# A change to a kernel

A Trainium2 kernel in raw Bass. Each change is traced through the code before it is run; then its result is given, and at the end why.

## The inputs

From the reference program:

~~~python
kernel_name = 'mk_prb_d2_jaxref_r8_4ac153'
~~~

The reference program's inputs, by name, type and shape:

~~~text
L0_attn_x: float32 [4, 512, 128]
L0_attn_w_qkv: float32 [128, 384]
L0_attn_w_out: float32 [128, 128]
L0_attn_b_out: float32 [128]
L0_ffn_ln1_g: float32 [128]
L0_ffn_ln1_b: float32 [128]
L0_ffn_ln2_g: float32 [128]
L0_ffn_ln2_b: float32 [128]
L0_ffn_Wq: float32 [128, 128]
L0_ffn_bq: float32 [128]
L0_ffn_Wk: float32 [128, 128]
L0_ffn_bk: float32 [128]
L0_ffn_Wv: float32 [128, 128]
L0_ffn_bv: float32 [128]
L0_ffn_Wo: float32 [128, 128]
L0_ffn_bo: float32 [128]
L0_ffn_Wr: float32 [128, 8]
L0_ffn_br: float32 [8]
L0_ffn_e_w1: float32 [8, 128, 512]
L0_ffn_e_b1: float32 [8, 512]
L0_ffn_e_w2: float32 [8, 512, 128]
L0_ffn_e_b2: float32 [8, 128]
L1_attn_W_query: float32 [16, 128, 8]
L1_attn_W_key: float32 [16, 128, 8]
L1_attn_W_val: float32 [16, 128, 8]
L1_attn_W_out: float32 [16, 8, 128]
L1_ffn_router_w: float32 [128, 8]
L1_ffn_w_in: float32 [8, 128, 128]
L1_ffn_b_in: float32 [8, 128]
L1_ffn_w_out: float32 [8, 128, 128]
L1_ffn_b_out: float32 [8, 128]
~~~

## The kernel

This version passes the check below. Parts that the changes do not touch are left out, as marked.

~~~python
from contextlib import ExitStack
import concourse.bass as bass
from concourse import mybir
F32 = mybir.dt.float32
BF16 = mybir.dt.bfloat16
ALU = mybir.AluOpType
ACT = mybir.ActivationFunctionType
AX_X = mybir.AxisListType.X
P = 128
TILES = 4
HEADS, HD = 16, 8
QUADS, QH = 4, 4
EXPERTS = 8
EPS = 1e-5
SCALE = float(HD) ** -0.5
WORK_BANKS = 3
PARTS = 3
MAX_ROW = 96
SUM_COL = 8
MASKED = -1e30
PER = 2048
CAUSAL = (True, True, False)
COL_G1, COL_B1, COL_G2, COL_B2, COL_BQ, COL_BK, COL_EB1 = range(7)
COL_BIN = COL_EB1 + 4 * EXPERTS
N_COLS = COL_BIN + EXPERTS
ROW_BOUT, ROW_BO, ROW_BV, ROW_BR = 0, P, 2 * P, 3 * P
N_ROW = 3 * P + EXPERTS
SLOT = {(1, 0): 0, (1, 1): 1, (0, 0): 2, (0, 1): 0, (2, 0): 1, (2, 1): 2}
COST = {"max": 3, "expert_in": 17, "expert_out": 17, "scores": 5, "values": 9, "project": 9, "turn": 5,
        "heads_turn": 4, "heads_back": 4, "out_project": 9, "route": 2, "route_turn": 4, "route_bias": 9}
def spread(main, extra):
    out, done, total, n = [], 0, sum(COST.get(step[0][0], 0) for step in main), 0
    for step in main:
        while n < len(extra) and done * len(extra) >= total * (n + 0.5):
            out += [extra[n]] if extra[n] else []
            n += 1
        out.append(step)
        done += COST.get(step[0][0], 0)
    return out + [step for step in extra[n:] if step]
def now(*steps):
    return [(step, False) for step in steps]
def ahead(*steps):
    return [(step, True) for step in steps]
def maxima(u, g, of=now):
    return of(*(("max", u, g, i, k) for i in range(TILES) for k in range(len(max_chunks(u, i)))))
def window(u, g, of, before=None, early=(), extra=(), late=()):
    steps = []
    for j in range(TILES):
        for k in range(len(score_pairs(u, j))):
            steps += of(("scores", u, g, j, k))
            if k == 0 and j == 0 and before:
                steps += before
            if k == 0 and j:
                steps += of(("values", u, g, j - 1))
            if k == 0 and j == 1:
                steps += early
    return spread(steps, list(extra)) + list(late)
def plans():
    def rest(u, g, of):
        return of(("values", u, g, TILES - 1))
    def turn(u, g, of=now):
        return of(("max_turn", u, g))
    def heads(u, g, of=now):
        return of(("heads_turn", u, g))
    def projection(u):
        return (("project", u, 0), ("project", u, 1), ("project", u, 2), ("parts", u))
    def stack(u, half):
        return tuple(("stack", u, half, n) for n in range(PARTS))
# ... lines 69 to 72 left out
    def take(count):
        out = []
        for _ in range(count):
            out.append(stream.pop(0))
            for entry in turns:
                entry[1] -= 1
            (_, u, g, i, k), is_ahead = out[-1]
            if i == TILES - 1 and k == len(max_chunks(u, i)) - 1:
                turns.append([turn(u, g, ahead if is_ahead else now), 2])
            while turns and turns[0][1] == 0:
                out += turns.pop(0)[0]
        return out
    def due():
        out = [step for entry in turns for step in entry[0]]
        turns.clear()
        return out
# ... lines 89 to 133 left out
    p += window(2, 2, now, rest(2, 1, now), early=heads(2, 1) + ahead(*stack(1, 1)), extra=take(16))
    p += window(2, 3, now, rest(2, 2, now), early=heads(2, 2), extra=take(12), late=rest(2, 3, now) + take(2))
    p += heads(2, 3) + take(len(stream)) + now(("heads_back", 2)) + due() + now(("out_project", 2), ("store",))
    return ([step for step, is_ahead in p if is_ahead], [step for step, _ in p],
            [step for step, is_ahead in p if not is_ahead])
def score_pairs(u, j):
    width = P * (TILES - j) if CAUSAL[u] else P * TILES
    per_bank = {P: 4, 2 * P: 2}.get(width, 1)
    heads = min(QH, 2 * per_bank)
    return [(list(range(c, c + heads)), width, per_bank) for c in range(0, QH, heads)]
def max_chunks(u, i):
    keys = P * (i + 1) if CAUSAL[u] else P * TILES
    per_bank = {P: 4, 2 * P: 2}.get(keys, 1)
    return [(list(range(c, c + per_bank)), keys) for c in range(0, QH, per_bank)]
class Signal:
    def __init__(self, nc, ctx, name, step=1, first=PER, each=PER):
        self.sem = ctx.enter_context(nc.semaphore(name))
        self.step, self.n, self.first, self.each = step, 0, first, each
    def count(self):
        self.n += self.step
        return self.n
class Counts:
    def __init__(self, eng, name, signals):
        self.eng, self.k = eng, 0
        self.kinds = sorted({(sig.first, sig.each) for sig in signals})
        self.registers = [eng.alloc_register(f"{name}_count{i}") for i in range(6)]
    def begin(self, number, owned):
        self.base = {(first, each): first * min(number, 1) + each * max(number - 1, 0) for first, each in self.kinds}
        self.number, self.looped = number + 1, False
        for sig in owned:
            sig.n = 0
    def begin_looped(self, b, owned):
        self.base = {(first, each): self.eng.snap(b * each + first) for first, each in self.kinds}
        self.number, self.looped = self.eng.snap(b + 2), True
        for sig in owned:
            sig.n = 0
    def at(self, sig, n):
        base = self.base[sig.first, sig.each]
        if not self.looped:
            return base + n
        register = self.registers[self.k % len(self.registers)]
        self.k += 1
        self.eng.reg_add(register, base, n)
        return register
# ... lines 178 to 186 left out
        self.slot, self.slot_before = {}, {}
# ... lines 188 to 193 left out
        self.landed = {}
        n_act = n_pool = 0
        for step in plan:
# ... lines 197 to 212 left out
        fills = {}
# ... lines 214 to 216 left out
        for step in plan:
# ... lines 218 to 253 left out
    def before(self, a, b):
        return a in self.place and self.place[a] < self.place[b]
def build(nc, x, proj, w_expert_in, w_expert_out, w_in, w_out, routers, cols, row, expert_bias, out):
    BATCH = x.shape[0]
    first_pass, middle_pass, last_pass = (Pass(plan) for plan in plans())
    ctx = ExitStack()
    with ctx:
        def sb(name, shape, dt=F32):
            return ctx.enter_context(nc.sbuf_tensor(name, shape, dt))
        signals = []
        def signal(name, counts_in=None, step=1):
            first, each = (counts_in(first_pass), counts_in(middle_pass)) if counts_in else (PER, PER)
            signals.append(Signal(nc, ctx, name, step, first, each))
            return signals[-1]
        projs = sb("projs", [P, 3, 4, P])
        ew1 = sb("ew1", [P, EXPERTS, 4, P])
        ew2 = sb("ew2", [P, EXPERTS, 4, P])
        win = sb("win", [P, EXPERTS, P])
        wout = sb("wout", [P, EXPERTS, P])
        router = sb("router", [P, 2, EXPERTS])
        col = sb("col", [P, N_COLS])
        rows = sb("rows", [P, N_ROW])
        ebias = sb("ebias", [EXPERTS, 2, P])
        ident = sb("ident", [P, P])
        ident16 = sb("ident16", [P, P], BF16)
        mask_qk = sb("mask_qk", [P, P], BF16)
        mask_kq = sb("mask_kq", [P, P], BF16)
# ... lines 281 to 290 left out
        q_stack = [sb(f"q_stack{s}", [P, HEADS // 2, TILES * P], BF16) for s in range(3)]
        k_stack = [sb(f"k_stack{s}", [P, HEADS // 2, TILES * P], BF16) for s in range(3)]
        v_ones = [sb(f"v_ones{u}", [P, TILES, HEADS, 32]) for u in range(3)]
        part = [sb(f"part{u}", [P, 2, PARTS, TILES * P], BF16) for u in range(3)]
# ... lines 295 to 304 left out
        stats = sb("stats", [P, TILES, 6])
# ... lines 306 to 317 left out
        psum = ctx.enter_context(nc.psum_tensor("psum", [P, 8, 512], F32))
        pair_bank = [psum[:, 0:2, :], psum[:, 2:4, :]]
        sum_bank = psum[:, 4, :]
        work_bank = [psum[:, 5 + n, :] for n in range(WORK_BANKS)]
        loaded = ctx.enter_context(nc.semaphore("loaded"))
        experts_loaded = ctx.enter_context(nc.semaphore("experts_loaded"))
        made = ctx.enter_context(nc.semaphore("made"))
        cleared = ctx.enter_context(nc.semaphore("cleared"))
        arrived = {e: ctx.enter_context(nc.semaphore(f"arrived_{e}")) for e in ("pe", "act", "dve", "pool", "sp")}
        passed = {e: ctx.enter_context(nc.semaphore(f"passed_{e}")) for e in arrived}
        work_full = signal("work_full")
        pair_full = signal("pair_full")
        values_done = signal("values_done")
        vector_done = signal("vector_done")
        probs_ready = signal("probs_ready")
        scalar_done = signal("scalar_done")
        gpsimd_done = signal("gpsimd_done")
        def fills(slot):
            return lambda ps: 16 * PARTS * sum(SLOT[step[1:3]] == slot for step in ps.landed)
        x_landed = signal("x_landed", lambda ps: 16 * (("load",) in ps.place), 16)
        q_landed = [signal(f"q_landed{slot}", fills(slot), 16) for slot in range(3)]
        k_landed = [signal(f"k_landed{slot}", fills(slot), 16) for slot in range(3)]
        max_landed = [signal("max_landed0", lambda ps: 16 * ((len(ps.max_quads) + 1) // 2), 16),
                      signal("max_landed1", lambda ps: 16 * (len(ps.max_quads) // 2), 16)]
        stored = signal("stored", lambda ps: 16 * (("store",) in ps.place), 16)
        N_LOADS, N_EXPERT_LOADS = 5, 4
        N_MADE, N_CLEARED = 9, 10
        STACK_DMAS = PARTS * PARTS
        block = ctx.enter_context(nc.Block())
        @block.vector
        def _(eng):
            U32 = mybir.dt.uint32
            for slot in (2, 0):
                for stack in (q_stack[slot], k_stack[slot]):
                    eng.memset(stack[64:P, :, :].bitcast(U32), 0).then_inc(cleared, 1)
            for u in range(3):
                eng.memset(v_ones[u][:, :, :, :], 0.0).then_inc(cleared, 1)
            eng.wait_ge(cleared, 7)
            for u in range(3):
                eng.memset(v_ones[u][:, :, :, SUM_COL:SUM_COL + 1], 1.0)
            for slot in (2, 0):
                eng.memset(k_stack[slot][MAX_ROW:MAX_ROW + PARTS, :, :].bitcast(U32), 0x3F803F80).then_inc(cleared, 1)
            eng.memset(minus_half[:, :], -0.5)
            for e in range(EXPERTS):
                eng.memset(rank[:, :, e:e + 1], float(EXPERTS - e))
            eng.wait_ge(loaded, 16 * N_LOADS)
            eng.wait_ge(made, N_MADE)
            eng.tensor_copy(ident16[:, :], ident[:, :]).then_inc(cleared, 1)
            counts = Counts(eng, "dve", signals)
            at = counts.at
            owned = (vector_done,)
            def run(ps, b):
                def bank(step):
                    eng.wait_ge(work_full.sem, at(work_full, ps.work[step] + 1))
                    return work_bank[ps.bank[step]]
                for step in ps.plan:
                    kind = step[0]
                    if kind == "stats":
                        what = step[1]
                        src = {"x": x_in, "h": xn, "a": a_sum, "y": acc}[what]
                        if what == "x":
                            eng.wait_ge(x_landed.sem, at(x_landed, 16))
                        eng.wait_ge(vector_done.sem, at(vector_done, vector_done.n))
                        for t in range(TILES):
                            eng.bn_stats(stats[:, t, :], src[:, t, :]).then_inc(vector_done.sem, 1)
                            n = vector_done.count()
                        eng.wait_ge(vector_done.sem, at(vector_done, n))
# ... lines 385 to 406 left out
                    elif kind == "turn":
                        src = bank(step)
                        if step[1] in ("x", "y"):
                            eng.tensor_copy(xT[:, :], src).then_inc(vector_done.sem, 1)
                            n = vector_done.count()
                        else:
                            g = COL_G1 if step[1] == "h" else COL_G2
                            eng.tensor_scalar(hT[:, :], src, col[:, g:g + 1], col[:, g + 1:g + 2],
                                              ALU.mult, ALU.add).then_inc(vector_done.sem, 1)
                            n = vector_done.count()
                        ps.work_freed[step] = n
                        ps.dve[step] = n
                    elif kind == "project" and step[2] < 2:
                        _, u, k = step
                        src = bank(step)
                        if u == 1:
                            c = (COL_BQ, COL_BK)[k]
                            eng.tensor_scalar(part[u][:, k, 0, :], src, col[:, c:c + 1], None, ALU.add).then_inc(vector_done.sem, 1)
                            n = vector_done.count()
                        else:
# ... lines 427 to 437 left out
                        else:
                            eng.tensor_tensor(rest[:, k, :], src, part[u][:, k, 0, :], ALU.subtract).then_inc(vector_done.sem, 1)
                            n = vector_done.count()
                        ps.work_freed[step] = n
                        ps.dve[step] = n
                    elif kind == "project":
                        u = step[1]
                        if ps.before(("values", u, QUADS - 1, TILES - 1), step):
                            eng.wait_ge(values_done.sem, at(values_done, ps.done["values", u, QUADS - 1, TILES - 1]))
                        v = bank(step).rearrange("p (t h c) -> p t h c", t=TILES, h=HEADS)
                        if u == 1:
                            bv = rows[:, ROW_BV:ROW_BV + P].rearrange("p (h c) -> p h c", h=HEADS)
                            for t in range(TILES):
                                eng.tensor_tensor(v_ones[u][:, t, :, 0:HD], v[:, t], bv, ALU.add).then_inc(vector_done.sem, 1)
                                n = vector_done.count()
                        else:
                            for t in range(TILES):
                                eng.tensor_copy(v_ones[u][:, t, :, 0:HD], v[:, t]).then_inc(vector_done.sem, 1)
                                n = vector_done.count()
                        ps.work_freed[step] = n
# ... lines 458 to 531 left out
                        def wide(t):
                            return t[:, :].unsqueeze(2).to_broadcast([P, TILES, EXPERTS])
# ... lines 534 to 635 left out
                eng.sem_inc(passed["dve"], 1)
                eng.wait_ge(arrived["sp"], counts.number)
                eng.sem_inc(passed["dve"], 1)
            counts.begin(0, owned)
# ... lines 640 to 644 left out
            run(last_pass, BATCH - 1)
        @block.scalar
        def _(eng):
            eng.wait_ge(loaded, 16 * N_LOADS)
            counts = Counts(eng, "act", signals)
            at = counts.at
            owned = (scalar_done, probs_ready)
            def run(ps, b):
                for step in ps.plan:
                    kind = step[0]
                    if kind == "project" and step[2] < 2:
                        _, u, k = step
                        eng.wait_ge(vector_done.sem, at(vector_done, ps.dve[step]))
                        eng.activation(part[u][:, k, 1, :], rest[:, k, :], ACT.Copy).then_inc(scalar_done.sem, 1)
                        assert scalar_done.count() == ps.act[step]
                    elif kind == "scores":
# ... lines 661 to 711 left out
                eng.sem_inc(passed["act"], 1)
                eng.wait_ge(arrived["sp"], counts.number)
                eng.sem_inc(passed["act"], 1)
            counts.begin(0, owned)
# ... lines 716 to 720 left out
            run(last_pass, BATCH - 1)
        @block.tensor
        def _(eng):
            eng.wait_ge(loaded, 16 * N_LOADS)
            eng.wait_ge(made, N_MADE)
            eng.wait_ge(cleared, N_CLEARED)
            counts = Counts(eng, "pe", signals)
            at = counts.at
            owned = (work_full, pair_full, values_done)
            def run(ps, b):
                def bank(step):
                    if ps.bank_before[step]:
                        eng.wait_ge(vector_done.sem, at(vector_done, ps.work_freed[ps.bank_before[step]]))
                    return work_bank[ps.bank[step]]
                def pair(step):
                    n = ps.pair[step]
                    if n >= 2:
                        eng.wait_ge(probs_ready.sem, at(probs_ready, n - 1))
                    return pair_bank[n % 2]
                for step in ps.plan:
                    kind = step[0]
                    if kind == "turn":
                        src = hn if step[1] in ("h", "a") else xn
                        eng.wait_ge(vector_done.sem, at(vector_done, ps.dve["norm", step[1]]))
                        dst = bank(step)
                        for t in range(TILES):
                            ins = eng.transpose(dst[:, t * P:(t + 1) * P], src[:, t, :], ident[:, :])
                        ins.then_inc(work_full.sem, 1)
                        work_full.count()
                    elif kind == "project":
                        _, u, k = step
                        src = hT if u == 1 else xT
                        eng.wait_ge(vector_done.sem, at(vector_done, ps.dve["turn", ("x", "h", "y")[u]]))
                        dst = bank(step)
                        if k < 2:
                            ins = eng.matmul(dst, projs[:, u, k, :], src[:, :], start=True, stop=True)
# ... lines 757 to 762 left out
                    elif kind == "max":
                        _, u, g, i, k = step
                        slot = SLOT[u, g // 2]
                        if (g % 2, i, k) == (0, 0, 0) and ps.before(("stack", u, g // 2, PARTS - 1), step):
                            n = 16 * STACK_DMAS * ps.landed["stack", u, g // 2, PARTS - 1]
                            eng.wait_ge(q_landed[slot].sem, at(q_landed[slot], n))
                            eng.wait_ge(k_landed[slot].sem, at(k_landed[slot], n))
                        hs, keys = max_chunks(u, i)[k]
                        dst = bank(step)
                        for c, h in enumerate(hs):
# ... lines 773 to 851 left out
                        eng.wait_ge(vector_done.sem, at(vector_done, ps.dve["turn", "a" if step[1] == 0 else "y"]))
# ... lines 853 to 918 left out
            run(last_pass, BATCH - 1)
        @block.gpsimd
        def _(eng):
            eng.memset(ident[:, :], 0.0).then_inc(made, 1)
            eng.memset(mask_qk[:, :], 0.0).then_inc(made, 1)
            eng.memset(mask_kq[:, :], 0.0).then_inc(made, 1)
            for n, stack in enumerate((q_stack[1], k_stack[1])):
                eng.wait_ge(made, 3 + n)
                eng.memset(stack[64:P, :, :].bitcast(mybir.dt.uint32), 0).then_inc(made, 1)
            eng.wait_ge(made, 5)
            eng.memset(k_stack[1][MAX_ROW:MAX_ROW + PARTS, :, :].bitcast(mybir.dt.uint32), 0x3F803F80)\
               .then_inc(made, 1)
            eng.wait_ge(made, 6)
            eng.affine_select(out=ident[:, :], in_=ident[:, :], compare_op=ALU.not_equal, fill=1.0, base=0,
                              pattern=[[-1, P]], channel_multiplier=1).then_inc(made, 1)
            eng.affine_select(out=mask_qk[:, :], in_=mask_qk[:, :], compare_op=ALU.is_ge, fill=MASKED, base=0,
                              pattern=[[-1, P]], channel_multiplier=1).then_inc(made, 1)
            eng.affine_select(out=mask_kq[:, :], in_=mask_kq[:, :], compare_op=ALU.is_ge, fill=MASKED, base=0,
                              pattern=[[1, P]], channel_multiplier=-1).then_inc(made, 1)
            eng.wait_ge(loaded, 16 * N_LOADS)
            eng.wait_ge(cleared, N_CLEARED)
            counts = Counts(eng, "pool", signals)
            at = counts.at
            owned = (gpsimd_done, *k_landed)
            def run(ps, b):
                for step in ps.plan:
                    kind = step[0]
                    if kind == "norm":
                        eng.wait_ge(vector_done.sem, at(vector_done, ps.dve["stats", step[1]]))
                        eng.tensor_tensor(rstd[:, :], var_eps[:, :], minus_half[:, :], ALU.pow).then_inc(gpsimd_done.sem, 1)
                        assert gpsimd_done.count() == ps.pool[step]
                    elif kind == "bias":
                        dst, src, row0 = ((x_bias, x_in, ROW_BOUT), (a_sum, xn, ROW_BO))[step[1]]
                        if ps.before(("norm", "a"), step):
                            eng.wait_ge(vector_done.sem, at(vector_done, ps.dve["residual"]))
                        else:
                            eng.wait_ge(vector_done.sem, at(vector_done, ps.dve["norm", "x"]))
                        for t in range(TILES):
                            eng.tensor_tensor(dst[:, t, :], src[:, t, :], rows[:, row0:row0 + P],
                                              ALU.add).then_inc(gpsimd_done.sem, 1)
                            n = gpsimd_done.count()
                        assert n == ps.pool[step]
                    elif kind == "stack":
                        _, u, half, j = step
                        slot, reader = SLOT[u, half], ps.stack_before[step]
                        if reader:
                            eng.wait_ge(pair_full.sem, at(pair_full, ps.pair[reader] + 1))
                            eng.sem_inc(passed["pool"], 1)
                        if j == 0:
                            eng.wait_ge(vector_done.sem, at(vector_done, ps.dve["project", u, 1]))
                            eng.sem_inc(passed["pool"], 1)
                        elif j == 1:
                            eng.wait_ge(scalar_done.sem, at(scalar_done, ps.act["project", u, 1]))
                            eng.sem_inc(passed["pool"], 1)
                        else:
                            eng.wait_ge(vector_done.sem, at(vector_done, ps.dve["part3", u, 1]))
                            eng.sem_inc(passed["pool"], 1)
                        for i in range(PARTS):
                            r = 24 * i + 8 * j
                            eng.dma_start(k_stack[slot][r:r + 8, :, :],
                                          part[u][64 * half:64 * half + 64, 1, j, :]).then_inc(k_landed[slot].sem, 16)
                            k_landed[slot].count()
                for slot in range(3):
                    if k_landed[slot].n:
                        eng.wait_ge(k_landed[slot].sem, at(k_landed[slot], k_landed[slot].n))
                        eng.sem_inc(passed["pool"], 1)
                eng.wait_ge(gpsimd_done.sem, at(gpsimd_done, gpsimd_done.n))
                eng.sem_inc(gpsimd_done.sem, PER - gpsimd_done.n)
                eng.sem_inc(arrived["pool"], 1)
                eng.wait_ge(arrived["pe"], counts.number)
                eng.sem_inc(passed["pool"], 1)
                eng.wait_ge(arrived["act"], counts.number)
                eng.sem_inc(passed["pool"], 1)
                eng.wait_ge(arrived["dve"], counts.number)
                eng.sem_inc(passed["pool"], 1)
                eng.wait_ge(arrived["sp"], counts.number)
                eng.sem_inc(passed["pool"], 1)
# ... lines 996 to 1001 left out
            run(last_pass, BATCH - 1)
        @block.sync
        def _(eng):
            for dst, src in ((projs[:, :, :, :], proj), (col[:, :], cols), (router[:, :, :], routers),
                             (rows[:, :], row.to_broadcast([P, N_ROW])), (ebias[:, :, :], expert_bias)):
                eng.dma_start(dst, src).then_inc(loaded, 16)
            for dst, src in ((ew1[:, :, :, :], w_expert_in), (ew2[:, :, :, :], w_expert_out),
                             (win[:, :, :], w_in), (wout[:, :, :], w_out)):
                eng.dma_start(dst, src).then_inc(experts_loaded, 16)
            eng.wait_ge(cleared, N_CLEARED)
            counts = Counts(eng, "sp", signals)
            at = counts.at
            owned = (x_landed, *q_landed, *max_landed, stored)
            def run(ps, b):
                for step in ps.plan:
                    kind = step[0]
                    if kind == "load":
                        following = bass.ds(b + 1, 1) if ps is middle_pass else slice(0, 1)
                        eng.dma_start(x_in[:, :, :], x[following, :, :].rearrange("b (t p) c -> p (b t) c", p=P))\
                           .then_inc(x_landed.sem, 16)
                        x_landed.count()
                    elif kind == "stack":
                        _, u, half, i = step
                        slot, reader = SLOT[u, half], ps.stack_before[step]
                        if reader:
                            eng.wait_ge(pair_full.sem, at(pair_full, ps.pair[reader] + 1))
                            eng.sem_inc(passed["sp"], 1)
                        if i == 0:
                            eng.wait_ge(vector_done.sem, at(vector_done, ps.dve["project", u, 0]))
                            eng.sem_inc(passed["sp"], 1)
                        elif i == 1:
                            eng.wait_ge(scalar_done.sem, at(scalar_done, ps.act["project", u, 0]))
                            eng.sem_inc(passed["sp"], 1)
                        else:
                            eng.wait_ge(vector_done.sem, at(vector_done, ps.dve["part3", u, 0]))
                            eng.sem_inc(passed["sp"], 1)
                        for j in range(PARTS):
                            r = 24 * i + 8 * j
                            eng.dma_start(q_stack[slot][r:r + 8, :, :],
                                          part[u][64 * half:64 * half + 64, 0, i, :]).then_inc(q_landed[slot].sem, 16)
                            q_landed[slot].count()
                    elif kind == "max_turn":
                        _, u, g = step
                        q = ps.max_quads.index((u, g))
                        slot, head0 = SLOT[u, g // 2], 4 * (g % 2)
                        eng.wait_ge(vector_done.sem, at(vector_done, ps.dve[step]))
                        eng.sem_inc(passed["sp"], 1)
                        eng.dma_start(q_stack[slot][MAX_ROW:MAX_ROW + PARTS, head0:head0 + 4, :],
                                      maxT[:, q % 2, :]).then_inc(max_landed[q % 2].sem, 16)
                        max_landed[q % 2].count()
                    elif kind == "store":
                        eng.wait_ge(vector_done.sem, at(vector_done, ps.dve["out_project", 2]))
                        eng.sem_inc(passed["sp"], 1)
                        this = bass.ds(b, 1) if ps is middle_pass else slice(BATCH - 1, BATCH)
                        eng.dma_start(out[this, :, :].rearrange("b (t p) c -> p (b t) c", p=P),
                                      acc[:, :, :]).then_inc(stored.sem, 16)
                        stored.count()
                for sig in (*q_landed, *max_landed, stored):
                    if sig.n:
                        eng.wait_ge(sig.sem, at(sig, sig.n))
                        eng.sem_inc(passed["sp"], 1)
                eng.sem_inc(arrived["sp"], 1)
                eng.wait_ge(arrived["pe"], counts.number)
                eng.sem_inc(passed["sp"], 1)
                eng.wait_ge(arrived["act"], counts.number)
                eng.sem_inc(passed["sp"], 1)
                eng.wait_ge(arrived["dve"], counts.number)
                eng.sem_inc(passed["sp"], 1)
                eng.wait_ge(arrived["pool"], counts.number)
                eng.sem_inc(passed["sp"], 1)
# ... lines 1072 to 1078 left out
def kernel(**inputs):
# ... lines 1080 to 1083 left out
    D = a["L0_attn_x"].shape[2]
    def by_channel(w):
        return w.reshape(*w.shape[:-1], 2, HEADS // 2, HD).swapaxes(-1, -2).reshape(w.shape)
    def of_heads(w):
        return w.transpose(1, 0, 2).reshape(D, D)
    wqkv = a["L0_attn_w_qkv"]
    proj = np.stack([
        np.stack([by_channel(wqkv[:, 0:D]), by_channel(wqkv[:, D:2 * D]), wqkv[:, 2 * D:], a["L0_attn_w_out"]], 1),
        np.stack([by_channel(a["L0_ffn_Wq"]), by_channel(a["L0_ffn_Wk"]), a["L0_ffn_Wv"], a["L0_ffn_Wo"]], 1),
        np.stack([by_channel(of_heads(a["L1_attn_W_query"])), by_channel(of_heads(a["L1_attn_W_key"])),
                  of_heads(a["L1_attn_W_val"]), a["L1_attn_W_out"].reshape(D, D)], 1)], 1)
    cols = np.stack([a["L0_ffn_ln1_g"], a["L0_ffn_ln1_b"], a["L0_ffn_ln2_g"], a["L0_ffn_ln2_b"],
                     by_channel(a["L0_ffn_bq"]), by_channel(a["L0_ffn_bk"]),
                     *a["L0_ffn_e_b1"].reshape(4 * EXPERTS, D), *a["L1_ffn_b_in"]], 1)
    row = np.concatenate([a["L0_attn_b_out"], a["L0_ffn_bo"], a["L0_ffn_bv"], a["L0_ffn_br"]])[None, :]
# ... lines 1099 to 1112 left out
    args = [nc.dram_tensor(name, value.shape, F32, kind="ExternalInput").ap() for name, value in arrays.items()]
    out = nc.dram_tensor("out", arrays["x"].shape, F32, kind="ExternalOutput").ap()
# ... lines 1115 to 1118 left out
~~~

## The check

Each version is built for the chip and then run in the instruction-level simulator with its race detector on. The run must end, and the outputs must be finite and agree with the reference within bounds. A version can fail by a data race, a semaphore race, a deadlock, NaN or inf, wrong values, a read of memory that it has not written, or a refusal by the build. The simulator fills memory that was never written with NaN and refuses most reads of bytes that still belong to an earlier tile. The race detector takes semaphore waits and drains, with what follows from them, as order. Queue order serves between TensorE's matmuls and transposes, except in the row-tile case below; on another engine it does not order a compute instruction's write after an earlier compute instruction's read, whatever the distance. It also counts as data races, when nothing orders them, two engines on one PSUM bank and 32-partition quadrant, reads included; two matmuls from different row tiles of one tiling mode into one bank and quadrant; and two Pool instructions in which different Q7 cores both read or both write the same 16 partitions, the cores being counted from each operand's start partition. A wait on an engine's compute instruction covers its earlier compute instructions. Most reads of SBUF or PSUM bytes last written under another tensor's name are refused, padding included.

## Change 1, to the kernel above

~~~diff
--- before.py
+++ after.py
@@ -14,6 +14,7 @@
 EPS = 1e-5
 SCALE = float(HD) ** -0.5
 WORK_BANKS = 3
+CLEAR_ORDER = (2, 0, 1)
 PARTS = 3
 MAX_ROW = 96
 SUM_COL = 8
@@ -134,7 +135,15 @@
     p += window(2, 2, now, rest(2, 1, now), early=heads(2, 1) + ahead(*stack(1, 1)), extra=take(16))
     p += window(2, 3, now, rest(2, 2, now), early=heads(2, 2), extra=take(12), late=rest(2, 3, now) + take(2))
     p += heads(2, 3) + take(len(stream)) + now(("heads_back", 2)) + due() + now(("out_project", 2), ("store",))
-    return ([step for step, is_ahead in p if is_ahead], [step for step, _ in p],
+    first = [step for step, is_ahead in p if is_ahead]
+    for before, steps in ((("stats", "x"), [("load_weights",), ("clear_v", 0)]),
+                          (("turn", "x"), [("clear_stack", 2)]),
+                          (("stack", 0, 0, 0), [("clear_v", 1), ("clear_v", 2)]),
+                          (("stack", 0, 1, 0), [("load_experts",), ("clear_stack", 0)]),
+                          (("stack", 1, 1, 0), [("clear_stack", 1)])):
+        n = first.index(before)
+        first[n:n] = steps
+    return (first, [step for step, _ in p],
             [step for step, is_ahead in p if not is_ahead])
 def score_pairs(u, j):
     width = P * (TILES - j) if CAUSAL[u] else P * TILES
@@ -319,10 +328,10 @@
         pair_bank = [psum[:, 0:2, :], psum[:, 2:4, :]]
         sum_bank = psum[:, 4, :]
         work_bank = [psum[:, 5 + n, :] for n in range(WORK_BANKS)]
+        first_loaded = ctx.enter_context(nc.semaphore("first_loaded"))
         loaded = ctx.enter_context(nc.semaphore("loaded"))
         experts_loaded = ctx.enter_context(nc.semaphore("experts_loaded"))
         made = ctx.enter_context(nc.semaphore("made"))
-        cleared = ctx.enter_context(nc.semaphore("cleared"))
         arrived = {e: ctx.enter_context(nc.semaphore(f"arrived_{e}")) for e in ("pe", "act", "dve", "pool", "sp")}
         passed = {e: ctx.enter_context(nc.semaphore(f"passed_{e}")) for e in arrived}
         work_full = signal("work_full")
@@ -332,37 +341,23 @@
         probs_ready = signal("probs_ready")
         scalar_done = signal("scalar_done")
         gpsimd_done = signal("gpsimd_done")
-        def fills(slot):
-            return lambda ps: 16 * PARTS * sum(SLOT[step[1:3]] == slot for step in ps.landed)
+        def fills(slot, dmas):
+            return lambda ps: 16 * dmas * sum(step[3] == 0 and SLOT[step[1:3]] == slot for step in ps.landed)
         x_landed = signal("x_landed", lambda ps: 16 * (("load",) in ps.place), 16)
-        q_landed = [signal(f"q_landed{slot}", fills(slot), 16) for slot in range(3)]
-        k_landed = [signal(f"k_landed{slot}", fills(slot), 16) for slot in range(3)]
+        SYNC_DMAS, GPSIMD_DMAS = 12, 6
+        sync_landed = [signal(f"sync_landed{slot}", fills(slot, SYNC_DMAS), 16) for slot in range(3)]
+        gpsimd_landed = [signal(f"gpsimd_landed{slot}", fills(slot, GPSIMD_DMAS), 16) for slot in range(3)]
         max_landed = [signal("max_landed0", lambda ps: 16 * ((len(ps.max_quads) + 1) // 2), 16),
                       signal("max_landed1", lambda ps: 16 * (len(ps.max_quads) // 2), 16)]
         stored = signal("stored", lambda ps: 16 * (("store",) in ps.place), 16)
         N_LOADS, N_EXPERT_LOADS = 5, 4
-        N_MADE, N_CLEARED = 9, 10
-        STACK_DMAS = PARTS * PARTS
+        N_MADE = 8
         block = ctx.enter_context(nc.Block())
         @block.vector
         def _(eng):
-            U32 = mybir.dt.uint32
-            for slot in (2, 0):
-                for stack in (q_stack[slot], k_stack[slot]):
-                    eng.memset(stack[64:P, :, :].bitcast(U32), 0).then_inc(cleared, 1)
-            for u in range(3):
-                eng.memset(v_ones[u][:, :, :, :], 0.0).then_inc(cleared, 1)
-            eng.wait_ge(cleared, 7)
-            for u in range(3):
-                eng.memset(v_ones[u][:, :, :, SUM_COL:SUM_COL + 1], 1.0)
-            for slot in (2, 0):
-                eng.memset(k_stack[slot][MAX_ROW:MAX_ROW + PARTS, :, :].bitcast(U32), 0x3F803F80).then_inc(cleared, 1)
             eng.memset(minus_half[:, :], -0.5)
             for e in range(EXPERTS):
                 eng.memset(rank[:, :, e:e + 1], float(EXPERTS - e))
-            eng.wait_ge(loaded, 16 * N_LOADS)
-            eng.wait_ge(made, N_MADE)
-            eng.tensor_copy(ident16[:, :], ident[:, :]).then_inc(cleared, 1)
             counts = Counts(eng, "dve", signals)
             at = counts.at
             owned = (vector_done,)
@@ -372,7 +367,13 @@
                     return work_bank[ps.bank[step]]
                 for step in ps.plan:
                     kind = step[0]
-                    if kind == "stats":
+                    if kind == "clear_v":
+                        _, u = step
+                        eng.memset(v_ones[u][:, :, :, :], 0.0).then_inc(vector_done.sem, 1)
+                        eng.wait_ge(vector_done.sem, at(vector_done, vector_done.count()))
+                        eng.memset(v_ones[u][:, :, :, SUM_COL:SUM_COL + 1], 1.0).then_inc(vector_done.sem, 1)
+                        ps.dve[step] = vector_done.count()
+                    elif kind == "stats":
                         what = step[1]
                         src = {"x": x_in, "h": xn, "a": a_sum, "y": acc}[what]
                         if what == "x":
@@ -410,6 +411,8 @@
                             eng.tensor_copy(xT[:, :], src).then_inc(vector_done.sem, 1)
                             n = vector_done.count()
                         else:
+                            if ps is first_pass:
+                                eng.wait_ge(loaded, 16 * N_LOADS)
                             g = COL_G1 if step[1] == "h" else COL_G2
                             eng.tensor_scalar(hT[:, :], src, col[:, g:g + 1], col[:, g + 1:g + 2],
                                               ALU.mult, ALU.add).then_inc(vector_done.sem, 1)
@@ -444,6 +447,8 @@
                         u = step[1]
                         if ps.before(("values", u, QUADS - 1, TILES - 1), step):
                             eng.wait_ge(values_done.sem, at(values_done, ps.done["values", u, QUADS - 1, TILES - 1]))
+                        if ps.before(("clear_v", u), step):
+                            eng.wait_ge(vector_done.sem, at(vector_done, ps.dve["clear_v", u]))
                         v = bank(step).rearrange("p (t h c) -> p t h c", t=TILES, h=HEADS)
                         if u == 1:
                             bv = rows[:, ROW_BV:ROW_BV + P].rearrange("p (h c) -> p h c", h=HEADS)
@@ -645,7 +650,6 @@
             run(last_pass, BATCH - 1)
         @block.scalar
         def _(eng):
-            eng.wait_ge(loaded, 16 * N_LOADS)
             counts = Counts(eng, "act", signals)
             at = counts.at
             owned = (scalar_done, probs_ready)
@@ -721,9 +725,6 @@
             run(last_pass, BATCH - 1)
         @block.tensor
         def _(eng):
-            eng.wait_ge(loaded, 16 * N_LOADS)
-            eng.wait_ge(made, N_MADE)
-            eng.wait_ge(cleared, N_CLEARED)
             counts = Counts(eng, "pe", signals)
             at = counts.at
             owned = (work_full, pair_full, values_done)
@@ -741,6 +742,8 @@
                     kind = step[0]
                     if kind == "turn":
                         src = hn if step[1] in ("h", "a") else xn
+                        if ps is first_pass and step[1] == "x":
+                            eng.wait_ge(made, N_MADE)
                         eng.wait_ge(vector_done.sem, at(vector_done, ps.dve["norm", step[1]]))
                         dst = bank(step)
                         for t in range(TILES):
@@ -750,6 +753,8 @@
                     elif kind == "project":
                         _, u, k = step
                         src = hT if u == 1 else xT
+                        if ps is first_pass and (u, k) == (0, 0):
+                            eng.wait_ge(first_loaded, 16)
                         eng.wait_ge(vector_done.sem, at(vector_done, ps.dve["turn", ("x", "h", "y")[u]]))
                         dst = bank(step)
                         if k < 2:
@@ -764,9 +769,9 @@
                         _, u, g, i, k = step
                         slot = SLOT[u, g // 2]
                         if (g % 2, i, k) == (0, 0, 0) and ps.before(("stack", u, g // 2, PARTS - 1), step):
-                            n = 16 * STACK_DMAS * ps.landed["stack", u, g // 2, PARTS - 1]
-                            eng.wait_ge(q_landed[slot].sem, at(q_landed[slot], n))
-                            eng.wait_ge(k_landed[slot].sem, at(k_landed[slot], n))
+                            n = 16 * ps.landed["stack", u, g // 2, PARTS - 1]
+                            eng.wait_ge(sync_landed[slot].sem, at(sync_landed[slot], SYNC_DMAS * n))
+                            eng.wait_ge(gpsimd_landed[slot].sem, at(gpsimd_landed[slot], GPSIMD_DMAS * n))
                         hs, keys = max_chunks(u, i)[k]
                         dst = bank(step)
                         for c, h in enumerate(hs):
@@ -919,31 +924,35 @@
             run(last_pass, BATCH - 1)
         @block.gpsimd
         def _(eng):
-            eng.memset(ident[:, :], 0.0).then_inc(made, 1)
-            eng.memset(mask_qk[:, :], 0.0).then_inc(made, 1)
-            eng.memset(mask_kq[:, :], 0.0).then_inc(made, 1)
-            for n, stack in enumerate((q_stack[1], k_stack[1])):
-                eng.wait_ge(made, 3 + n)
-                eng.memset(stack[64:P, :, :].bitcast(mybir.dt.uint32), 0).then_inc(made, 1)
-            eng.wait_ge(made, 5)
-            eng.memset(k_stack[1][MAX_ROW:MAX_ROW + PARTS, :, :].bitcast(mybir.dt.uint32), 0x3F803F80)\
-               .then_inc(made, 1)
-            eng.wait_ge(made, 6)
-            eng.affine_select(out=ident[:, :], in_=ident[:, :], compare_op=ALU.not_equal, fill=1.0, base=0,
-                              pattern=[[-1, P]], channel_multiplier=1).then_inc(made, 1)
+            for tile in (ident, ident16, mask_qk, mask_kq):
+                eng.memset(tile[:, :], 0.0).then_inc(made, 1)
+            eng.wait_ge(made, 4)
+            for tile in (ident, ident16):
+                eng.affine_select(out=tile[:, :], in_=tile[:, :], compare_op=ALU.not_equal, fill=1.0, base=0,
+                                  pattern=[[-1, P]], channel_multiplier=1).then_inc(made, 1)
             eng.affine_select(out=mask_qk[:, :], in_=mask_qk[:, :], compare_op=ALU.is_ge, fill=MASKED, base=0,
                               pattern=[[-1, P]], channel_multiplier=1).then_inc(made, 1)
             eng.affine_select(out=mask_kq[:, :], in_=mask_kq[:, :], compare_op=ALU.is_ge, fill=MASKED, base=0,
                               pattern=[[1, P]], channel_multiplier=-1).then_inc(made, 1)
-            eng.wait_ge(loaded, 16 * N_LOADS)
-            eng.wait_ge(cleared, N_CLEARED)
             counts = Counts(eng, "pool", signals)
             at = counts.at
-            owned = (gpsimd_done, *k_landed)
+            owned = (gpsimd_done, *gpsimd_landed)
             def run(ps, b):
                 for step in ps.plan:
                     kind = step[0]
-                    if kind == "norm":
+                    if kind == "clear_stack":
+                        slot = step[1]
+                        n = N_MADE + 3 * CLEAR_ORDER.index(slot)
+                        eng.wait_ge(made, n)
+                        eng.wait_ge(gpsimd_done.sem, at(gpsimd_done, gpsimd_done.n))
+                        eng.memset(q_stack[slot][64:P, :, :].bitcast(mybir.dt.uint32), 0).then_inc(made, 1)
+                        eng.wait_ge(made, n + 1)
+                        eng.memset(k_stack[slot][64:P, :, :].bitcast(mybir.dt.uint32), 0).then_inc(made, 1)
+                        eng.wait_ge(made, n + 2)
+                        eng.memset(k_stack[slot][MAX_ROW:MAX_ROW + PARTS, :, :].bitcast(mybir.dt.uint32), 0x3F803F80)\
+                           .then_inc(made, 1)
+                        eng.wait_ge(made, n + 3)
+                    elif kind == "norm":
                         eng.wait_ge(vector_done.sem, at(vector_done, ps.dve["stats", step[1]]))
                         eng.tensor_tensor(rstd[:, :], var_eps[:, :], minus_half[:, :], ALU.pow).then_inc(gpsimd_done.sem, 1)
                         assert gpsimd_done.count() == ps.pool[step]
@@ -952,6 +961,7 @@
                         if ps.before(("norm", "a"), step):
                             eng.wait_ge(vector_done.sem, at(vector_done, ps.dve["residual"]))
                         else:
+                            eng.wait_ge(loaded, 16 * N_LOADS)
                             eng.wait_ge(vector_done.sem, at(vector_done, ps.dve["norm", "x"]))
                         for t in range(TILES):
                             eng.tensor_tensor(dst[:, t, :], src[:, t, :], rows[:, row0:row0 + P],
@@ -960,27 +970,29 @@
                         assert n == ps.pool[step]
                     elif kind == "stack":
                         _, u, half, j = step
+                        if j == PARTS - 1:
+                            continue
                         slot, reader = SLOT[u, half], ps.stack_before[step]
+                        if ps is first_pass:
+                            eng.wait_ge(made, N_MADE + 3 * CLEAR_ORDER.index(slot) + 3)
                         if reader:
                             eng.wait_ge(pair_full.sem, at(pair_full, ps.pair[reader] + 1))
                             eng.sem_inc(passed["pool"], 1)
                         if j == 0:
                             eng.wait_ge(vector_done.sem, at(vector_done, ps.dve["project", u, 1]))
                             eng.sem_inc(passed["pool"], 1)
-                        elif j == 1:
+                        else:
                             eng.wait_ge(scalar_done.sem, at(scalar_done, ps.act["project", u, 1]))
-                            eng.sem_inc(passed["pool"], 1)
-                        else:
-                            eng.wait_ge(vector_done.sem, at(vector_done, ps.dve["part3", u, 1]))
                             eng.sem_inc(passed["pool"], 1)
                         for i in range(PARTS):
                             r = 24 * i + 8 * j
                             eng.dma_start(k_stack[slot][r:r + 8, :, :],
-                                          part[u][64 * half:64 * half + 64, 1, j, :]).then_inc(k_landed[slot].sem, 16)
-                            k_landed[slot].count()
+                                          part[u][64 * half:64 * half + 64, 1, j, :])\
+                               .then_inc(gpsimd_landed[slot].sem, 16)
+                            gpsimd_landed[slot].count()
                 for slot in range(3):
-                    if k_landed[slot].n:
-                        eng.wait_ge(k_landed[slot].sem, at(k_landed[slot], k_landed[slot].n))
+                    if gpsimd_landed[slot].n:
+                        eng.wait_ge(gpsimd_landed[slot].sem, at(gpsimd_landed[slot], gpsimd_landed[slot].n))
                         eng.sem_inc(passed["pool"], 1)
                 eng.wait_ge(gpsimd_done.sem, at(gpsimd_done, gpsimd_done.n))
                 eng.sem_inc(gpsimd_done.sem, PER - gpsimd_done.n)
@@ -1002,16 +1014,9 @@
             run(last_pass, BATCH - 1)
         @block.sync
         def _(eng):
-            for dst, src in ((projs[:, :, :, :], proj), (col[:, :], cols), (router[:, :, :], routers),
-                             (rows[:, :], row.to_broadcast([P, N_ROW])), (ebias[:, :, :], expert_bias)):
-                eng.dma_start(dst, src).then_inc(loaded, 16)
-            for dst, src in ((ew1[:, :, :, :], w_expert_in), (ew2[:, :, :, :], w_expert_out),
-                             (win[:, :, :], w_in), (wout[:, :, :], w_out)):
-                eng.dma_start(dst, src).then_inc(experts_loaded, 16)
-            eng.wait_ge(cleared, N_CLEARED)
             counts = Counts(eng, "sp", signals)
             at = counts.at
-            owned = (x_landed, *q_landed, *max_landed, stored)
+            owned = (x_landed, *sync_landed, *max_landed, stored)
             def run(ps, b):
                 for step in ps.plan:
                     kind = step[0]
@@ -1020,9 +1025,21 @@
                         eng.dma_start(x_in[:, :, :], x[following, :, :].rearrange("b (t p) c -> p (b t) c", p=P))\
                            .then_inc(x_landed.sem, 16)
                         x_landed.count()
+                    elif kind == "load_weights":
+                        eng.dma_start(projs[:, 0:1, :, :], proj[:, 0:1, :, :]).then_inc(first_loaded, 16)
+                        for dst, src in ((col[:, :], cols), (rows[:, :], row.to_broadcast([P, N_ROW])),
+                                         (projs[:, 1:3, :, :], proj[:, 1:3, :, :]), (router[:, :, :], routers),
+                                         (ebias[:, :, :], expert_bias)):
+                            eng.dma_start(dst, src).then_inc(loaded, 16)
+                    elif kind == "load_experts":
+                        for dst, src in ((ew1[:, :, :, :], w_expert_in), (ew2[:, :, :, :], w_expert_out),
+                                         (win[:, :, :], w_in), (wout[:, :, :], w_out)):
+                            eng.dma_start(dst, src).then_inc(experts_loaded, 16)
                     elif kind == "stack":
                         _, u, half, i = step
                         slot, reader = SLOT[u, half], ps.stack_before[step]
+                        if ps is first_pass:
+                            eng.wait_ge(made, N_MADE + 3 * CLEAR_ORDER.index(slot) + 3)
                         if reader:
                             eng.wait_ge(pair_full.sem, at(pair_full, ps.pair[reader] + 1))
                             eng.sem_inc(passed["sp"], 1)
@@ -1038,8 +1055,18 @@
                         for j in range(PARTS):
                             r = 24 * i + 8 * j
                             eng.dma_start(q_stack[slot][r:r + 8, :, :],
-                                          part[u][64 * half:64 * half + 64, 0, i, :]).then_inc(q_landed[slot].sem, 16)
-                            q_landed[slot].count()
+                                          part[u][64 * half:64 * half + 64, 0, i, :])\
+                               .then_inc(sync_landed[slot].sem, 16)
+                            sync_landed[slot].count()
+                        if i == PARTS - 1:
+                            eng.wait_ge(vector_done.sem, at(vector_done, ps.dve["part3", u, 1]))
+                            eng.sem_inc(passed["sp"], 1)
+                            for n in range(PARTS):
+                                r = 24 * n + 8 * i
+                                eng.dma_start(k_stack[slot][r:r + 8, :, :],
+                                              part[u][64 * half:64 * half + 64, 1, i, :])\
+                                   .then_inc(sync_landed[slot].sem, 16)
+                                sync_landed[slot].count()
                     elif kind == "max_turn":
                         _, u, g = step
                         q = ps.max_quads.index((u, g))
@@ -1056,7 +1083,7 @@
                         eng.dma_start(out[this, :, :].rearrange("b (t p) c -> p (b t) c", p=P),
                                       acc[:, :, :]).then_inc(stored.sem, 16)
                         stored.count()
-                for sig in (*q_landed, *max_landed, stored):
+                for sig in (*sync_landed, *max_landed, stored):
                     if sig.n:
                         eng.wait_ge(sig.sem, at(sig, sig.n))
                         eng.sem_inc(passed["sp"], 1)
~~~

### Trace

1. Hunks, in order:
   - `CLEAR_ORDER` is added. `plans()` inserts `load_weights`, `clear_v`, `clear_stack` and `load_experts` into the first plan.
   - Semaphore `first_loaded` is added and `cleared` removed.
   - `q_landed`/`k_landed` become `sync_landed`/`gpsimd_landed` (12 and 6 DMAs), and `N_MADE` becomes 8.
   - Vector: prologue memsets and the `ident16` copy go. `clear_v`, a `loaded` wait at turn h and a `clear_v` wait at the v projection come in.
   - Scalar and tensor: prologue waits go. Tensor waits on `made` at turn x, on `first_loaded` at project (0,0), and on new totals at max.
   - Pool: `ident16` is built there, `clear_stack` is added, `loaded` is waited for in bias, and stack part 2 is skipped.
   - Sync: loads become plan steps, stacks wait on `made`, and sync issues the third k part.

2. Plan insertions. Does `first.index(...)` find each key, and do the slots come in the order 2, 0, 1? Lines 69 to 72 and 89 to 133 are left out, so the places of `("stack", 0, 0, 0)` and `("stack", 0, 1, 0)` are not visible. `ahead(*stack(1, 1))` is printed, so the slot 1 key is in the first plan. `SLOT` gives (0,0)→2, (0,1)→0, (1,1)→1, which matches `CLEAR_ORDER` if half 0 of u=0 comes first. Only a different hidden order could break it: a `clear_stack` waiting for made 14 with 11 present would hang. Nothing printed shows such an order.

3. `made` arithmetic. Four memsets give 4, then `wait_ge(made, 4)`, then four selects give 8 = `N_MADE`. Slot 2: n = 8, increments to 9, 10, 11. Slot 0: n = 11, to 14. Slot 1: n = 14, to 17. Sync and Pool stack steps wait for 11, 14 and 17 for slots 2, 0 and 1. Only Pool increments, and each threshold needs every earlier increment, so no other increment can stand in.

4. Pool cores. Memsets at partition 64 and at 96 put different Q7 cores on the same partitions as instructions starting at 0; the Trainium skill's GPSIMD page says consecutive Pool instructions are no barrier between cores. `wait_ge(made, n)` covers the selects or the previous clear, and `gpsimd_done.n` covers norm and bias work. Waits n+1 and n+2 separate the three memsets, and n+3 precedes whatever follows. Every compute neighbour on the engine is fenced.

5. `ident16` on Pool: memset and `affine_select` in BF16 over [P, P], the same form already used for `mask_qk`, with fill 1.0 on the diagonal. This operand is SBUF, so it is legal for Pool. Tensor waits for made ≥ 8 before the first transpose, which covers `ident`, `ident16` and both masks for later tensor steps.

6. Vector memsets without increments: `minus_half` and `rank`. Does Pool's pow still see `minus_half`? Pool waits for `ps.dve["stats", ...]`, a later Vector instruction, and such a wait covers the earlier memset. `rank` is read on Vector far after the waits at `stats`.

7. `clear_v`. For u = 0 the counts are 1 and 2: full memset, wait 1, ones in column 8, count 2. Next, `stats` waits for 2. u = 1 and 2 come before stack (0,0,0), two more counts each. The v projection writes columns 0:8 after waiting for `ps.dve["clear_v", u]`, when that step is earlier in the pass. For u = 2, projected in a later pass, `before` returns false; Vector's own later `vector_done` waits already cover the memset. Tensor reads `v_ones` after the Vector projection, so the zero padding and the ones column are covered through it.

8. Weights. `first_loaded` gets one DMA, 16, covering `projs[:, 0:1]`, all four u = 0 matrices. `loaded` gets col, rows, projs 1:3, router, ebias: 5 × 16 = 80 = `16 * N_LOADS`. Does any consumer run before? Project 0 on tensor waits for `first_loaded`. Turn h on Vector waits for 80 before reading `col`, and project 1 on tensor waits for that turn, hence transitively for 80; `rows[ROW_BV]` follows on Vector. Pool's bias reads `rows` after its own wait in the else branch. The other branch follows `residual`, by which time Vector has passed turn h. Scalar's part copy needs no weights; lines 661 to 711 are left out, though expert biases depend on steps after turn h. Expert waits lie in left-out lines.

9. Landing totals. A stack has three steps. Sync: 3 × 3 q DMAs plus 3 k DMAs at i = 2, total 12. Pool: j = 0 and 1 give 6. `fills` counts steps with `step[3] == 0`, one per stack; the old form, 16·3 per step, shows that `landed` holds all three keys. One fill needs 192 and 96, two need 384 and 192. Tensor waits for `12 * 16 * landed` and `6 * 16 * landed`, full totals of all DMAs issued on that semaphore so far, and a refill waits for the reader through `pair_full`. A partial mix therefore cannot satisfy the wait.

10. Rows of the moved k part. i = 2: r = 24n + 16 for n = 0, 1, 2, i.e. rows 16, 40, 64, eight each. Pool j = 0: 0, 24, 48; j = 1: 8, 32, 56. Rows 0 to 71 are covered once. Row 64 overlaps the memset from 64; sync waits for `made` first. The source is `part[u][..., 1, 2, :]`, waited for by `part3, u, 1`. On reuse, the slot's reader wait precedes on sync itself.

11. Could that extra sync wait hang? Sync waits for `part3` of k, which Vector makes from scalar and Vector work only; it needs nothing from the stack DMAs of this step. Pool skipping j = 2 by `continue` drops no increment that anyone still counts. Pool's final wait uses `gpsimd_landed[slot].n`, sync's uses `sync_landed[slot].n`.

12. `max_turn` writes rows 96 to 98 of `q_stack` after the zero memset: sync has passed the `made` wait for that slot's stack. Tensor's reads of memset rows 72 to 127 follow from the landed DMAs, issued after that wait.

13. Register use: `kinds` grows by a few pairs because the sync and Pool totals differ. Whether `snap` has room is not shown; the growth is small.

14. Weighing: no certain fault appears. The residual risk is hidden plan order and the expert lines. The riskiest new access is sync's k DMA over row 64 after Pool's memset, closed by `eng.wait_ge(made, N_MADE + 3 * CLEAR_ORDER.index(slot) + 3)`. The forecast is that the version passes.

Verdict before the run: it passes the check (chance of passing: 83 in 100).

### Result

The version passed the check.

## Why change 1 passed

A near version failed with a data race:

~~~text
RaceCondition: Serialization hazard (Pool instruction with Q7 core 4 writing SBUF partitions 64-79 then Pool instruction with Q7 core 0 writing SBUF partitions 64-79): the earlier instruction is Pool instruction #14 and engine Pool is only synchronized with Pool instructions through #13 when the current instruction issues; two Q7 cores both reading, or both writing, the same 16 SBUF partitions at the same time can corrupt data and hang the Pool engine (seen on trn2 hardware). Make the Pool engine wait for the earlier instruction's completion before it issues the current one.
Earlier instruction:
[cut]
~~~

From that version to this one:

~~~diff
--- before.py
+++ after.py
@@ -945,9 +945,12 @@
                         n = N_MADE + 3 * CLEAR_ORDER.index(slot)
                         eng.wait_ge(made, n)
+                        eng.wait_ge(gpsimd_done.sem, at(gpsimd_done, gpsimd_done.n))
                         eng.memset(q_stack[slot][64:P, :, :].bitcast(mybir.dt.uint32), 0).then_inc(made, 1)
+                        eng.wait_ge(made, n + 1)
                         eng.memset(k_stack[slot][64:P, :, :].bitcast(mybir.dt.uint32), 0).then_inc(made, 1)
                         eng.wait_ge(made, n + 2)
                         eng.memset(k_stack[slot][MAX_ROW:MAX_ROW + PARTS, :, :].bitcast(mybir.dt.uint32), 0x3F803F80)\
                            .then_inc(made, 1)
+                        eng.wait_ge(made, n + 3)
                     elif kind == "norm":
                         eng.wait_ge(vector_done.sem, at(vector_done, ps.dve["stats", step[1]]))
~~~

The change moves the stack clears into the Pool plan, between `norm` and `bias` work that starts at partition 0. The `clear_stack` memsets start at partition 64, so core 0 writes partitions 64-79, which core 4 writes in an instruction starting at 0.

The near version kept `eng.wait_ge(made, n)`, but for slot 2 that count, 8, is reached by the selects, which come before the `norm` pow, so that wait does not cover it. The message fits: core 4 first, then core 0. The pair is not named; likely it is the `pow` into `rstd` and the first `q_stack` memset, and a `bias` add before a later clear has the same shape. `eng.wait_ge(gpsimd_done.sem, at(gpsimd_done, gpsimd_done.n))` now orders either.

On the way out, `eng.wait_ge(made, n + 3)` finishes the memset at 96 before the next instruction from 0. `n + 2`, already present, orders the memset at 96 after both at 64. The two memsets at 64 use the same cores on the same partitions, so `n + 1` is not what this message asks for. None of the three added waits was run alone.

The deciding rule, two cores on the same 16 partitions, comes from the message, which reports it seen on trn2. The GPSIMD page of the Trainium skill agrees that consecutive Pool instructions are no barrier between cores. In the old kernel Pool cleared only slot 1, in the prologue, fenced by `made`, before any plan step; Vector cleared slots 2 and 0.

The trace in hindsight. The forecast was right. Step 4 decided it: `gpsimd_done.n` covers norm and bias, which is where the near version broke, and n+3 fences what follows. The counts recompute: `made` thresholds 11, 14 and 17; landing totals 16 × 12 = 192 and 16 × 6 = 96; k rows 16, 40 and 64 for the moved part; 5 × 16 = 80 for `loaded`.

Step 2 (plan order), step 7 (u = 2 projected later), step 8 (the `residual` branch and the expert waits), step 11 (how `part3` is made) and step 13 (`snap` room) rested on left-out lines or a guess. The pass shows that the hidden order and register room did not break this build and simulated run.

To carry over. When Pool instructions that start at a nonzero partition are moved among Pool work that starts at partition 0, check on both sides that a wait, on whichever semaphore, or an explicit drain covers the earlier of the two instructions.
